# A change to a kernel

A Trainium2 kernel in Tile for eight cores. Each change is traced through the code before it is run; then its result is given, and at the end why.

## The inputs

From the reference program:

~~~python
kernel_name = 'mk_seq_postln_d2_jaxref_r8_6c1e16'
~~~

The reference program's inputs, by name, type and shape, before any split over the cores:

~~~text
L0_attn_x: bfloat16 [4, 512, 512]
L0_attn_A_log: bfloat16 [512, 16]
L0_attn_D: bfloat16 [512]
L0_attn_x_proj_w: bfloat16 [48, 512]
L0_attn_dt_proj_w: bfloat16 [512, 16]
L0_attn_dt_proj_b: bfloat16 [512]
L0_ffn_router_w: bfloat16 [512, 16]
L0_ffn_router_b: bfloat16 [16]
L0_ffn_router_bias: bfloat16 [16]
L0_ffn_ew1: bfloat16 [16, 512, 128]
L0_ffn_eb1: bfloat16 [16, 128]
L0_ffn_ew2: bfloat16 [16, 512, 128]
L0_ffn_eb2: bfloat16 [16, 128]
L0_ffn_ew3: bfloat16 [16, 128, 512]
L0_ffn_eb3: bfloat16 [16, 512]
L0_ffn_sw1: bfloat16 [512, 256]
L0_ffn_sb1: bfloat16 [256]
L0_ffn_sw2: bfloat16 [512, 256]
L0_ffn_sb2: bfloat16 [256]
L0_ffn_sw3: bfloat16 [256, 512]
L0_ffn_sb3: bfloat16 [512]
L1_attn_w_q: bfloat16 [512, 512]
L1_attn_w_k: bfloat16 [512, 512]
L1_attn_w_v: bfloat16 [512, 512]
L1_attn_w_o: bfloat16 [512, 512]
L1_ffn_w1: bfloat16 [1792, 512]
L1_ffn_w1_scale: bfloat16 [14, 4]
L1_ffn_w3: bfloat16 [1792, 512]
L1_ffn_w3_scale: bfloat16 [14, 4]
L1_ffn_w2: bfloat16 [512, 1792]
L1_ffn_w2_scale: bfloat16 [4, 14]
~~~

## The kernel

This version passes the check below. Parts that the changes do not touch are left out, as marked.

~~~python
import ml_dtypes
import numpy as np
import concourse.bass as bass
from concourse import mybir
from concourse.libnrt import PhysicalAddress, get_dma_mask_from_physical, logical_to_physical_core_id
F = mybir.dt.float32
B = mybir.dt.bfloat16
H = mybir.dt.float16
AL = mybir.AluOpType
AF = mybir.ActivationFunctionType
AX = mybir.AxisListType
PSUM = bass.MemoryType.PSUM
ET = mybir.EngineType
AB = ("core_a", "core_b")
ALLC = ("core_a", "core_b", "hbm")
GROUPS = [list(range(8))]
def input_shard_spec():
    return {
        "L0_attn_x": (AB, None, None),
        "L0_attn_A_log": ("hbm", None),
        "L0_attn_D": ("hbm",),
        "L0_attn_dt_proj_w": ("hbm", None),
        "L0_attn_dt_proj_b": ("hbm",),
        "L1_attn_w_q": (ALLC, None),
        "L1_attn_w_k": (ALLC, None),
        "L1_attn_w_v": (AB, "hbm"),
        "L1_attn_w_o": (AB, "hbm"),
        "L1_ffn_w1": ("hbm", AB),
        "L1_ffn_w1_scale": ("hbm", AB),
        "L1_ffn_w3": ("hbm", AB),
        "L1_ffn_w3_scale": ("hbm", AB),
        "L1_ffn_w2": (AB, "hbm"),
        "L1_ffn_w2_scale": (AB, "hbm"),
    }
def _peer(arm, f):
    r = arm.logical % 8
    ph = logical_to_physical_core_id(arm.logical - r + f(r), arm.node_id_4)
    pa = PhysicalAddress.from_phys(ph, node_id=arm.node_id_4)
    return r, pa, get_dma_mask_from_physical(int(arm) % 128, ph)
def kernel(tc, ins, outs):
    nc = tc.nc
# ... lines 42 to 52 left out
    with ExitStack() as ctx:
        P = ctx.enter_context(tc.tile_pool(name="persist", bufs=1))
        def sb(shape, dt=B, name=None, pool=P, **kw):
            return pool.tile(shape, dt, name=name, **kw)
# ... lines 57 to 59 left out
        idHt = sb([128, 128], H, "idH")
        nc.gpsimd.tensor_copy(idHt[:], ident)
        idH = idHt[:]
        tie = cst[:, 128:144]
        selH = cst[:, 145:273]
        ones_col = cst[:, 273:274]
        iot = cst[0:1, 274:290]
        indc = sb([128, 1], F, "indc")
        nc.vector.tensor_copy(indc[:], cst[:, 144:145])
        pid_v = nc.vector.partition_id()
        hb_v = pid_v % 2
        S1cm = tc.tile_pool(name="s1", bufs=1)
# ... lines 72 to 118 left out
        for q in range(4):
            s = slice(q * 4, q * 4 + 4)
            nc.sync.dma_start(out=ew1[:, s], in_=ins["L0_ffn_ew1"][s].rearrange("e (p k) i -> p e k i", k=4))
            nc.sync.dma_start(out=ew2[:, s], in_=ins["L0_ffn_ew2"][s].rearrange("e (p k) i -> p e k i", k=4))
        for a in range(2):
            cs = slice(a * 128, a * 128 + 128)
            nc.sync.dma_start(out=ew1[:, 16 + a], in_=ins["L0_ffn_sw1"][:, cs].rearrange("(p k) i -> p k i", k=4))
            nc.sync.dma_start(out=ew2[:, 16 + a], in_=ins["L0_ffn_sw2"][:, cs].rearrange("(p k) i -> p k i", k=4))
        ones_row = sb([1, 128], B, "ones_row")
        nc.vector.memset(ones_row[:], 1.0)
        nhalf = sb([128, 2], F, "nhalf")
        nc.gpsimd.memset(nhalf[:], -0.5)
        payA = sb([128, 1024], B, "payA")
        payF = sb([128, 2688], B, "payF")
        agA = sb([128, 8, 1024], B, "agA")
        agF = sb([128, 8, 2688], B, "agF")
        rbuf = sb([128, 2, 256], H, "rbuf")
        x2r = sb([128, 2, 4, 128], H, "x2r")
        gat = [sb([128, 8, 512], B, "gat%d" % i) for i in range(2)]
        for g in gat:
            nc.vector.memset(g[:].rearrange("p r d -> p (r d)").bitcast(F), 0.0)
        cc = ctx.enter_context(
            tc.collective(replica_groups=GROUPS, shared_outs=[agA[:], agF[:], rbuf[:], x2r[:], gat[0][:], gat[1][:]], sems=7)
        )
        vb = sb([128, 4, 256], H, "vb")
        x1n = sb([128, 2, 512], H, "x1n")
        def ln_stats(pieces, name, eps=1e-5):
            st = sb([128, 2, 2, 6], F, name + "_st")
            mv = sb([128, 2, 2], F, name + "_mv")
            rs = sb([128, 2], F, name + "_rs")
            for i in range(len(pieces[0])):
                for tb, pcs in enumerate(pieces):
                    nc.vector.bn_stats(out=st[:, tb, i, :], in_=pcs[i])
            for tb, pcs in enumerate(pieces):
                nc.vector.bn_aggr(out=mv[:, tb, :], in_=st[:, tb, 0 : len(pcs), :].rearrange("p a b -> p (a b)"))
            nc.vector.tensor_scalar(out=rs[:], in0=mv[:, :, 1], scalar1=eps, scalar2=None, op0=AL.add)
            nc.gpsimd.tensor_tensor(out=rs[:], in0=rs[:], in1=nhalf[:], op=AL.pow)
            return mv, rs
        def layernorm(vs, dst, name):
            for tb, v in enumerate(vs):
                st = sb([128, 6], F, "%s_st%d" % (name, tb))
                mv = sb([128, 2], F, "%s_mv%d" % (name, tb))
                rs = sb([128, 1], F, "%s_rs%d" % (name, tb))
                nc.vector.bn_stats(out=st[:], in_=v)
                nc.vector.bn_aggr(out=mv[:], in_=st[:])
                nc.vector.tensor_scalar(out=rs[:], in0=mv[:, 1:2], scalar1=1e-5, scalar2=None, op0=AL.add)
                nc.gpsimd.tensor_tensor(out=rs[:], in0=rs[:], in1=nhalf[:, 0:1], op=AL.pow)
                nc.vector.tensor_scalar(out=dst[:, tb, :], in0=v, scalar1=mv[:, 0:1], scalar2=rs[:], op0=AL.subtract, op1=AL.mult)
        with tc.tile_pool(name="ps1", bufs=1, space=PSUM) as PP:
            def tp_tile():
                return PP.tile([128, 1024], B, name="tp", tag="tp", bufs=2)
            xT = sb([128, 4, 512], B, "xT", S1)
            for t in range(4):
                tp = tp_tile()
                for k in range(4):
                    nc.tensor.transpose(tp[:, k * 128 : (k + 1) * 128], xt[:, t, k * 128 : (k + 1) * 128], ident)
                (nc.vector.tensor_copy if t % 2 == 0 else nc.scalar.copy)(
                    out=xT[:, :, t * 128 : (t + 1) * 128], in_=tp[:, 0:512].rearrange("p (k t) -> p k t", k=4)
                )
# ... lines 178 to 187 left out
            xps = PP.tile([128, 2, 512], F, name="xps", tag="bc", bufs=2)
            for t in range(4):
                for k in range(4):
                    nc.tensor.matmul(
                        xps[0:48, 0, t * 128 : (t + 1) * 128], wxT[:, k, :], xT[:, k, t * 128 : (t + 1) * 128],
                        start=(t == 0 and k == 0), stop=(t == 3 and k == 3), skip_group_check=True,
                    )
            xhi = sb([48, 512], H, "xhi", S1)
# ... lines 196 to 198 left out
            dtps = PP.tile([128, 2, 512], F, name="dtps", tag="bc", bufs=2)
# ... lines 200 to 219 left out
            acc = PP.tile([128, 4, 256], F, name="acc", tag="acc")
# ... lines 221 to 232 left out
            def outer(n):
                hc = S1.tile([128, 2, 512], H, name="hc", tag="hc", bufs=3)
                (nc.gpsimd if n in POOLHC else nc.vector).tensor_tensor(
                    out=hc[:], in0=hs[n][:], in1=cs[n][:, 1:2, :].to_broadcast([128, 2, 512]), op=AL.mult
                )
                for t in range(4):
                    for b in range(2):
                        nc.tensor.matmul(
                            acc[:, t, b * 128 : (b + 1) * 128], hc[:, b, t * 128 : (t + 1) * 128], idH,
                            start=False, stop=(n == 15 and t % 2 == 1 and b == 1), skip_group_check=True,
                        )
            sch = ctx.enter_context(ExitStack())
            sch.enter_context(tc.manual_schedule(engines={ET.DVE, ET.Pool}))
            for n in range(16):
# ... lines 247 to 249 left out
                bc = PP.tile([128, 2, 512], F, name="bc", tag="bc", bufs=2)
# ... lines 251 to 253 left out
                bcs = S1.tile([128, 2, 512], H, name="bcs", tag="bcs", bufs=5)
# ... lines 255 to 259 left out
                dBx = S1.tile([128, 2, 512], H, name="dBx", tag="dBx", bufs=4)
                (nc.gpsimd if n else nc.vector).tensor_tensor(out=dBx[:], in0=u[:], in1=bcs[:, 0:1, :].to_broadcast([128, 2, 512]), op=AL.mult)
                h = S1.tile([128, 2, 512], H, name="h", tag="h", bufs=4)
# ... lines 263 to 287 left out
                if n == 5:
                    inc = cc.remote_dma_broadcast_einops(agA[:], payA[:], remote_sem=cc.sems[0], repeat="R p f -> S p R f")
                    cc.wait_inc(cc.sems[0], inc, acquire=[agA[:]])
            outer(15)
            for hf in range(2):
                (nc.scalar.copy if hf else nc.vector.tensor_copy)(out=vb[:, hf * 2 : hf * 2 + 2, :], in_=acc[:, hf * 2 : hf * 2 + 2, :])
            for arm in tc.SwitchCoreId([ET.Pool]):
                r, pa, mask = _peer(arm, lambda r: r ^ 1)
                o = 2 - 2 * (r % 2)
                cc.remote_dma(rbuf[:], vb[:, o : o + 2, :], remote_sem=cc.sems[1], pid=pa.pnc, routing_id=pa.rid, dma_engine_mask=mask)
            cc.wait_inc(cc.sems[1], bin(mask).count("1"), acquire=[rbuf[:]])
            own = [vb[:, bass.ds(hb_v * 2 + tb, 1), :].rearrange("p a c -> p (a c)") for tb in range(2)]
            mv, rs = ln_stats([[own[tb], rbuf[:, tb, :]] for tb in range(2)], "ln1", 1e-5 / 4096)
# ... lines 301 to 314 left out
        def transpose_x(PPool, xn, dst, strided, tag="tpx"):
            for tb in range(2):
                tp = PPool.tile([128, 4, 128], H, name="tpx", tag=tag, bufs=2)
                for k in range(4):
                    src = xn[:, tb, :].rearrange("t (p k) -> t p k", k=4)[:, :, k] if strided else xn[:, tb, k * 128 : (k + 1) * 128]
                    nc.tensor.transpose(tp[:, k, :], src, idH)
                (nc.vector.tensor_copy if tb else nc.scalar.copy)(out=dst[:, :, tb * 128 : (tb + 1) * 128], in_=tp[:])
        Q0 = ctx.enter_context(tc.tile_pool(name="q0", bufs=1))
        x2n = sb([128, 2, 512], H, "x2n", Q0)
        x2T = sb([128, 2, 4, 128], H, "x2T", Q0)
        x3n = sb([128, 2, 512], H, "x3n", Q0)
        qkp = sb([128, 8, 1024], B, "qkp", Q0)
        with tc.tile_pool(name="m", bufs=1) as M, tc.tile_pool(name="psm", bufs=1, space=PSUM) as PP:
# ... lines 328 to 333 left out
            lg = PP.tile([128, 2, 16], F, name="lg", tag="gb", bufs=2)
# ... lines 335 to 338 left out
            mx = sb([128, 2], F, "mx", M)
# ... lines 340 to 369 left out
            for tb in range(2):
# ... lines 371 to 375 left out
                tp = PP.tile([128, 4, 128], H, name="tpx", tag="tpx", bufs=2)
                nc.tensor.transpose(tp[0:16, 0, :], gate[:, tb, :], idH)
                nc.vector.tensor_copy(out=gT[0:16, tb * 128 : (tb + 1) * 128], in_=tp[0:16, 0, :])
            yps = [PP.tile([128, 512], F, name="y%d" % tb, tag="y%d" % tb) for tb in range(2)]
# ... lines 380 to 392 left out
            inc = cc.remote_dma_broadcast_einops(agF[:], payF[:], remote_sem=cc.sems[2], repeat="R p f -> S p R f")
            cc.wait_inc(cc.sems[2], inc, acquire=[agF[:]])
            sch2.close()
            cps = PP.tile([128, 2, 256], F, name="gb", tag="gb", bufs=2)
# ... lines 397 to 407 left out
            nc.vector.max(out=vals[:, 8:16], in_=key[:])
            nc.vector.tensor_scalar(out=key[:], in0=vals[:], scalar1=0.5, scalar2=32.0, op0=AL.is_ge, op1=AL.mult)
            nc.vector.tensor_tensor(out=ids[:, 0:16], in0=key[:], in1=vals[:], op=AL.subtract)
            nc.vector.reduce_sum(out=nus[:], in_=used[:], axis=AX.X)
            nc.vector.tensor_copy(out=ids[:, 16:17], in_=nus[:])
            WORK = [ET.PE, ET.Activation, ET.DVE]
            def load_ids(lo, hi, top):
                _, v = nc.values_load_multi_w_load_instructions(ids[0:1, lo:hi], engines=WORK, min_val=0, max_val=top, skip_runtime_bounds_check_because="sorted expert numbers and their count lie in range by construction")
                return v
            def expert(e, last=False):
                static = isinstance(e, int)
                hps = PP.tile([128, 2, 256], F, name="hps", tag="hps", bufs=2)
                for w, W in enumerate((ew1, ew2)):
                    for k in range(4):
                        lhs = W[:, e, k, :] if static else W[:, bass.ds(e, 1), k, :].rearrange("p a i -> p (a i)")
                        nc.tensor.matmul(hps[:, w, :], lhs, x1T[:, k, :], start=(w == 0 and k == 0), stop=(w == 1 and k == 3), skip_group_check=True)
                if static:
                    b1, b2 = bcol[:, 32 + e - 16 : 33 + e - 16], bcol[:, 34 + e - 16 : 35 + e - 16]
                    w3 = ew3[:, e, :]
                else:
                    b1, b2 = bcol[:, bass.ds(e, 1)], bcol[:, bass.ds(e + 16, 1)]
                    w3 = ew3[:, bass.ds(e, 1), :].rearrange("p a o -> p (a o)")
                s = M.tile([128, 256], F, name="s", tag="s", bufs=3)
                nc.scalar.activation(out=s[:], in_=hps[:, 0, :], func=AF.Silu, bias=b1)
                hg = M.tile([128, 256], B if static else F, name="hg", tag="hg%d" % static, bufs=4)
                nc.vector.scalar_tensor_tensor(out=hg[:], in0=hps[:, 1, :], scalar=b2, in1=s[:], op0=AL.add, op1=AL.mult)
                if not static:
                    gbs = PP.tile([128, 2, 256], F, name="gb", tag="gb", bufs=2)
                    nc.tensor.matmul(gbs[:, 0, :], idH[0:16, bass.ds(e, 1)].to_broadcast([16, 128]), gT[0:16, :], start=True, stop=True)
                    hg2 = M.tile([128, 256], B, name="hg2", tag="hg2", bufs=4)
                    nc.vector.tensor_tensor(out=hg2[:], in0=gbs[:, 0, :], in1=hg[:], op=AL.mult)
                    hg = hg2
                for tb in range(2):
                    nc.tensor.matmul(yps[tb][:], hg[:, tb * 128 : (tb + 1) * 128], w3, start=False, stop=last)
            expert(16)
            expert(17)
            (nused,) = load_ids(16, 17, 16)
            for e in load_ids(0, 6, 15):
                expert(e)
            with tc.If(nused > 6):
                for e in load_ids(6, 10, 15):
                    expert(e)
                with tc.If(nused > 10):
                    for e in load_ids(10, 16, 15):
                        expert(e)
            for tb in range(2):
                nc.tensor.matmul(yps[tb][:], gT[:, tb * 128 : (tb + 1) * 128], eb3x[:], start=False, stop=True)
            layernorm([yps[tb][:] for tb in range(2)], x2n, "ln2")
        agVO = agA[:].rearrange("p (m s2) f -> p m s2 f", s2=2)
        with tc.tile_pool(name="a", bufs=1) as A, tc.tile_pool(name="psa", bufs=1, space=PSUM) as PP:
            for tb in range(2):
                tp = PP.tile([128, 4, 128], H, name="tpx", tag="po", bufs=2)
                for k in range(4):
                    nc.tensor.transpose(tp[:, k, :], x2n[:, tb, k * 128 : (k + 1) * 128], idH)
                (nc.vector.tensor_copy if tb else nc.scalar.copy)(out=x2T[:, tb], in_=tp[:])
                for arm in tc.SwitchCoreId([ET.Pool]):
                    r, pa, mask = _peer(arm, lambda r: r ^ 1)
                    cc.remote_dma(
                        x2r[:, tb].rearrange("p k t -> p (k t)"), x2T[:, tb].rearrange("p k t -> p (k t)"), remote_sem=cc.sems[3 + 3 * tb],
                        pid=pa.pnc, routing_id=pa.rid, dma_engine_mask=mask,
                    )
                cc.wait_inc(cc.sems[3 + 3 * tb], bin(mask).count("1"), acquire=[x2r[:, tb]])
            Va = sb([128, 4, 32, 17], H, "Va", A)
            nc.gpsimd.memset(Va[:, :, :, 16:17], 1.0)
            at = sb([128, 2, 512], H, "at", A)
            aT = sb([128, 4, 256], H, "aT", A)
            shf = sb([128, 1], F, "shf", A)
            nc.gpsimd.memset(shf[:], 70.0)
            rcpall = sb([128, 8, 8], F, "rcpall", A)
            warm = sb([128, 1], F, "warm", A)
            Ks, Qp, Qa, pos, pts, sq = {}, {}, {}, {}, {}, {}
            def bank(tag="prj"):
                return PP.tile([128, 512], F, name="prj", tag=tag, bufs=2 if tag == "po" else 1)
            def proj_q(g, ps, act=False):
                for k in range(4):
                    nc.tensor.matmul(ps, qkp[:, g, k * 128 : (k + 1) * 128], x2T[:, :, k, :], start=(k == 0), stop=(k == 3))
                Qp[g] = A.tile([128, 256], H, name="Qp", tag="Qp", bufs=4)
                if act:
                    nc.scalar.mul(out=Qp[g][:], in_=ps, mul=0.25)
                else:
                    nc.vector.tensor_scalar(out=Qp[g][:], in0=ps, scalar1=0.25, scalar2=None, op0=AL.mult)
            def squares(g, act=False):
                sq[g] = A.tile([128, 768], B, name="sq", tag="sq", bufs=3)
                if act:
                    nc.scalar.activation(out=sq[g][:, 256:768], in_=Ks[g][:], func=AF.Square)
                else:
                    nc.gpsimd.tensor_tensor(out=sq[g][:, 256:768], in0=Ks[g][:], in1=Ks[g][:], op=AL.mult)
                nc.gpsimd.tensor_tensor(out=sq[g][:, 0:256], in0=Qp[g][:], in1=Qp[g][:], op=AL.mult)
            def proj_k(g, ps, parts=(0, 1)):
                for s in parts:
                    for k in range(4):
                        nc.tensor.matmul(ps[:, s * 256 : (s + 1) * 256], qkp[:, g, 512 + k * 128 : 640 + k * 128], (x2T, x2r)[s][:, :, k, :], start=(s == 0 and k == 0), stop=(s == 1 and k == 3), skip_group_check=True)
                if 1 not in parts:
                    return
                Ks[g] = A.tile([128, 512], H, name="Ks", tag="Ks", bufs=5)
                nc.vector.tensor_scalar(out=Ks[g][:], in0=ps, scalar1=indc[:], scalar2=None, op0=AL.add)
            bds = {}
            def bound_a(g):
                nk, nq = bank(), bank("mx")
                nc.tensor.matmul(nk[:], selH, sq[g][:, 256:768], start=True, stop=True)
                nc.tensor.matmul(nq[:, 0:256], selH, sq[g][:, 0:256], start=True, stop=True)
                km = A.tile([128, 1], F, name="km", tag="km", bufs=2)
                nc.vector.tensor_reduce(out=km[:], in_=nk[:], axis=AX.X, op=AL.max)
                bds[g] = A.tile([128, 256], F, name="bd", tag="bd", bufs=2)
                nc.vector.tensor_scalar(out=bds[g][:], in0=nq[:, 0:256], scalar1=km[:], scalar2=1.02, op0=AL.mult, op1=AL.mult)
            def bound_b(g):
                rt = A.tile([128, 256], mybir.dt.int32, name="rt", tag="rt", bufs=2)
                nc.vector.tensor_scalar(out=rt[:], in0=bds[g][:].bitcast(mybir.dt.int32), scalar1=0.5, scalar2=532676608.0, op0=AL.mult, op1=AL.add)
                q = A.tile([128, 256], H, name="Qa", tag="Qa", bufs=4)
                nc.vector.tensor_tensor(out=q[:], in0=Qp[g][:], in1=rt[:].bitcast(F), op=AL.subtract)
                Qa[2 * g], Qa[2 * g + 1] = q[:, 0:128], q[:, 128:256]
            def maxpass(g):
                mps = bank()
                for qb in range(2):
                    nm = A.tile([128, 128], H, name="negm", tag="negm", bufs=2)
                    nc.vector.memset(nm[:], 0.0)
                    for j in range(4):
                        sp = bank("mx")
                        pr = slice(32 * j, 32 * j + 32)
                        nc.tensor.matmul(sp[:], Qp[g][pr, qb * 128 : (qb + 1) * 128], Ks[g][pr, :], start=True, stop=True)
                        nc.vector.tensor_reduce(out=nm[:, 32 * j + 16 : 32 * j + 17], in_=sp[:], axis=AX.X, op=AL.max, negate=True)
                    nc.tensor.matmul(mps[:, qb * 128 : (qb + 1) * 128], nm[:], idH, start=(qb == 0), stop=(qb == 1), skip_group_check=True)
                q = A.tile([128, 256], H, name="Qa", tag="Qa", bufs=4)
                nc.vector.tensor_tensor(out=q[:], in0=mps[:, 0:256], in1=Qp[g][:], op=AL.add)
                Qa[2 * g], Qa[2 * g + 1] = q[:, 0:128], q[:, 128:256]
            def soft(u, s, bias=0.0):
                g = u // 2
                sT = PP.tile([128, 2, 4, 128], F, name="sT", tag="sT", bufs=2)
                for kb in range(4):
                    for jj in range(2):
                        j = 2 * s + jj
                        pr = slice(32 * j, 32 * j + 32)
                        nc.tensor.matmul(sT[:, jj, kb, :], Ks[g][pr, kb * 128 : (kb + 1) * 128], Qa[u][pr, :], start=(kb == 0), stop=(kb == 3), skip_group_check=True)
                pts[u, s] = A.tile([128, 2, 4, 128], B, name="pt", tag="pt", bufs=3)
                nc.scalar.activation(out=pts[u, s][:], in_=sT[:], func=AF.Exp, bias=bias)
            def pv(u, s):
                g, qb = u // 2, u % 2
                if qb == 0 and s == 0:
                    pos[g] = PP.tile([128, 2, 4, 32], F, name="po", tag="po", bufs=2)
                for jj in range(2):
                    j = 2 * s + jj
                    for kb in range(4):
                        nc.tensor.matmul(
                            pos[g][:, qb, j, 0:17], pts[u, s][:, jj, kb, :], Va[:, kb, g * 4 + j, :],
                            start=(qb == 0 and j == 0 and kb == 0), stop=(qb == 1 and j == 3 and kb == 3), skip_group_check=True,
                        )
            def norm(g):
                po = pos[g]
                rcp = rcpall[:, g, :].rearrange("p (q j) -> p q j", q=2)
                nc.vector.reciprocal(out=rcp, in_=po[:, :, :, 16])
                nc.vector.tensor_tensor(
                    out=at[:, :, g * 64 : (g + 1) * 64].rearrange("p q (j c) -> p q j c", c=16), in0=po[:, :, :, 0:16],
                    in1=rcp.unsqueeze(3).to_broadcast([128, 2, 4, 16]), op=AL.mult,
                )
            def feat(k):
                tp = PP.tile([128, 2, 128], H, name="tpo", tag="mx", bufs=1)
                for tb in range(2):
                    nc.tensor.transpose(tp[:, tb, :], at[:, tb, k * 128 : (k + 1) * 128], idH)
                nc.vector.tensor_copy(out=aT[:, k, :].rearrange("p (t c) -> p t c", t=2), in_=tp[:])
            def project_out(name):
                vps = []
                for tb in range(2):
                    ps = bank("po")
                    nc.tensor.matmul(ps[:], idH, x2n[:, tb, :], start=True, stop=False)
                    for k in range(4):
                        o = 768 + (k % 2) * 128
                        nc.tensor.matmul(ps[:], aT[:, k, tb * 128 : (tb + 1) * 128], agVO[:, :, k // 2, o : o + 128], start=False, stop=(k == 3))
                    vps.append(ps[:])
                layernorm(vps, x3n, name)
            with tc.manual_schedule(engines={ET.PE, ET.Activation, ET.DVE}):
                nc.scalar.activation(out=warm[:], in_=shf[:], func=AF.Exp, scale=0.0)
                def proj_v(kp):
                    ps = PP.tile([128, 2, 512], F, name="sT", tag="sT", bufs=2)
                    xx = (x2T, x2r)[kp]
                    for k2 in range(2):
                        for d in range(4):
                            o = 512 + (d % 2) * 128
                            nc.tensor.matmul(ps[:, k2, :], xx[:, k2, d, :], agVO[:, :, d // 2, o : o + 128], start=(d == 0), stop=(d == 3))
                    nc.scalar.copy(out=Va[:, 2 * kp : 2 * kp + 2, :, 0:16], in_=ps[:].rearrange("p k (h c) -> p k h c", c=16))
                kps = {0: bank("po"), 1: bank("po")}
                proj_q(0, bank()[:, 0:256], True)
                proj_k(0, kps[0][:], (0,))
                proj_q(1, bank("mx")[:, 0:256], True)
                proj_k(1, kps[1][:], (0,))
                proj_q(2, bank()[:, 0:256], True)
                proj_k(0, kps[0][:], (1,))
                squares(0, True)
                proj_k(1, kps[1][:], (1,))
                proj_v(0)
                bound_a(0)
                bound_b(0)
                squares(1, True)
                proj_k(2, bank("po")[:])
                squares(2, True)
                proj_v(1)
                bound_a(1)
                bound_b(1)
                for u in range(16):
                    g = u // 2
                    more = g + 3 < 8
                    soft(u, 0, shf[:])
                    if u:
                        pv(u - 1, 1)
                    if u and u % 2 == 0:
                        norm(g - 1)
                        if g + 1 < 8:
                            bound_b(g + 1)
                    if more and u % 2 == 0:
                        kps[g] = bank("prj" if u else "po")
                        proj_k(g + 3, kps[g][:], (0,))
                    if more and u % 2 == 1:
                        proj_q(g + 3, bank("mx")[:, 0:256])
                        squares(g + 3)
                    soft(u, 1, shf[:])
                    if more and u % 2 == 0:
                        proj_k(g + 3, kps[g][:], (1,))
                    pv(u, 0)
                    if u in (6, 10, 14):
                        feat((u - 6) // 4)
                    if u % 2 == 1 and g + 2 < 8:
                        bound_a(g + 2)
                pv(15, 1)
                norm(7)
                feat(3)
            okm = sb([128, 64], F, "okm", A)
            okl = sb([128, 1], F, "okl", A)
            okb = sb([128, 1], B, "okb", A)
            oki = sb([1, 1], mybir.dt.int32, "oki", A)
            rall = rcpall[:].rearrange("p a b -> p (a b)")
            nc.vector.tensor_scalar(out=okm[:], in0=rall, scalar1=1e28, scalar2=None, op0=AL.is_le)
            nc.vector.scalar_tensor_tensor(out=okm[:], in0=rall, scalar=1e-33, in1=okm[:], op0=AL.is_ge, op1=AL.mult)
            nc.vector.tensor_reduce(out=okl[:], in_=okm[:], axis=AX.X, op=AL.min)
            nc.vector.tensor_copy(out=okb[:], in_=okl[:])
            okp = bank()
            nc.tensor.matmul(okp[0:1, 0:1], okb[:], ones_col, start=True, stop=True)
            nc.vector.tensor_copy(out=oki[:], in_=okp[0:1, 0:1])
            project_out("ln3")
            safe = nc.values_load(oki[0:1, 0:1], engines=[ET.PE, ET.Activation, ET.DVE, ET.Pool, ET.SP], min_val=0, max_val=128)
            with tc.If(safe < 128):
                for g in range(8):
                    proj_k(g, bank()[:])
                    proj_q(g, bank()[:, 0:256])
                    maxpass(g)
                    for u in (2 * g, 2 * g + 1):
                        for s in range(2):
                            soft(u, s)
                            pv(u, s)
                    norm(g)
                for k in range(4):
                    feat(k)
                project_out("ln3b")
        with tc.tile_pool(name="f", bufs=1) as Fp, tc.tile_pool(name="psf", bufs=1, space=PSUM) as PP:
            x3T = sb([128, 4, 256], H, "x3T", Fp)
            transpose_x(PP, x3n, x3T, False)
            hT = sb([128, 14, 256], B, "hT", Fp)
            yps = [PP.tile([128, 512], F, name="fy%d" % tb, tag="y%d" % tb) for tb in range(2)]
            ag2 = agF[:].rearrange("p (m s2) f -> p m s2 f", s2=2)
            for n in range(14):
                hps = PP.tile([128, 2, 256], F, name="hps", tag="hps", bufs=4)
                for w in range(2):
                    for k in range(4):
                        o = w * 896 + (n % 7) * 128
                        nc.tensor.matmul(hps[:, w, :], agF[:, 2 * k + n // 7, o : o + 128], x3T[:, k, :], start=(w == 0 and k == 0), stop=(w == 1 and k == 3), skip_group_check=True)
                s = Fp.tile([128, 256], F, name="s", tag="s", bufs=3)
                nc.scalar.activation(out=s[:], in_=hps[:, 0, :], func=AF.Silu)
                nc.vector.tensor_tensor(out=hT[:, n, :], in0=hps[:, 1, :], in1=s[:], op=AL.mult)
            o4 = sb([128, 2, 512], B, "o4", Fp)
            for tb in range(2):
                nc.tensor.matmul(yps[tb][:], idH, x3n[:, tb, :], start=True, stop=False)
                for n in range(14):
                    o = 1792 + (n % 7) * 128
                    nc.tensor.matmul(yps[tb][:], hT[:, n, tb * 128 : (tb + 1) * 128], ag2[:, :, n // 7, o : o + 128], start=False, stop=(n == 13))
            layernorm([yps[tb][:] for tb in range(2)], o4, "ln4")
            for tb in range(2):
                for arm in tc.SwitchCoreId([ET.Pool]):
                    base = arm.logical - arm.logical % 8
                    phys = [logical_to_physical_core_id(base + i, arm.node_id_4) for i in range(8)]
                    masks = [get_dma_mask_from_physical(phys[i] % 128, phys[0]) for i in range(8)]
                    r = arm.logical % 8
                    if r:
                        pa = PhysicalAddress.from_phys(phys[0], node_id=arm.node_id_4)
                        cc.remote_dma(gat[tb][:, r, :], o4[:, tb, :], remote_sem=cc.sems[4 + tb], pid=pa.pnc, routing_id=pa.rid, dma_engine_mask=masks[r])
                    else:
                        nc.gpsimd.tensor_copy(gat[tb][:, 0, :], o4[:, tb, :])
                        cc.wait_inc(cc.sems[4 + tb], sum(bin(m).count("1") for m in masks[1:]), acquire=[gat[tb][:, 1:8, :]])
                for q in range(4):
                    (nc.sync, nc.scalar)[q % 2].dma_start(
                        out=out[q].rearrange("(r t p) d -> t p r d", r=2, t=2)[tb],
                        in_=gat[tb][:, 2 * q : 2 * q + 2, :],
                    )
~~~

## The check

Each version is built for the chip and then run in the instruction-level simulator with its race detector on. The run must end, and the outputs must be finite and agree with the reference within bounds. A version can fail by a data race, a semaphore race, a deadlock, NaN or inf, wrong values, a read of memory that it has not written, or a refusal by the build. The simulator fills memory that was never written with NaN and refuses most reads of bytes that still belong to an earlier tile. Tile gives a tile its slot at its first write; tiles of one tag take their slots in the order in which the code first writes them, while other ready work may be reordered; a deadlock over slots is found when the kernel is built.

## Change 1, to the kernel above

~~~diff
--- before.py
+++ after.py
@@ -14,6 +14,9 @@
 AB = ("core_a", "core_b")
 ALLC = ("core_a", "core_b", "hbm")
 GROUPS = [list(range(8))]
+KG = ((0,), (1, 2), (3, 4), (5, 6, 7))
+KSH = ((1, 256), (2, 258), (2, 258), (3, 258))
+KLOC = {g: (m, i) for m, gs in enumerate(KG) for i, g in enumerate(gs)}
 def input_shard_spec():
     return {
         "L0_attn_x": (AB, None, None),
@@ -133,12 +136,13 @@
         agA = sb([128, 8, 1024], B, "agA")
         agF = sb([128, 8, 2688], B, "agF")
         rbuf = sb([128, 2, 256], H, "rbuf")
-        x2r = sb([128, 2, 4, 128], H, "x2r")
+        KR = [sb([128, n, w], H, "KR%d" % m) for m, (n, w) in enumerate(KSH)]
+        VR = sb([128, 2, 32, 17], H, "VR")
         gat = [sb([128, 8, 512], B, "gat%d" % i) for i in range(2)]
         for g in gat:
             nc.vector.memset(g[:].rearrange("p r d -> p (r d)").bitcast(F), 0.0)
         cc = ctx.enter_context(
-            tc.collective(replica_groups=GROUPS, shared_outs=[agA[:], agF[:], rbuf[:], x2r[:], gat[0][:], gat[1][:]], sems=7)
+            tc.collective(replica_groups=GROUPS, shared_outs=[agA[:], agF[:], rbuf[:], VR[:], gat[0][:], gat[1][:]] + [t[:] for t in KR], sems=10)
         )
         vb = sb([128, 4, 256], H, "vb")
         x1n = sb([128, 2, 512], H, "x1n")
@@ -460,15 +464,9 @@
                 for k in range(4):
                     nc.tensor.transpose(tp[:, k, :], x2n[:, tb, k * 128 : (k + 1) * 128], idH)
                 (nc.vector.tensor_copy if tb else nc.scalar.copy)(out=x2T[:, tb], in_=tp[:])
-                for arm in tc.SwitchCoreId([ET.Pool]):
-                    r, pa, mask = _peer(arm, lambda r: r ^ 1)
-                    cc.remote_dma(
-                        x2r[:, tb].rearrange("p k t -> p (k t)"), x2T[:, tb].rearrange("p k t -> p (k t)"), remote_sem=cc.sems[3 + 3 * tb],
-                        pid=pa.pnc, routing_id=pa.rid, dma_engine_mask=mask,
-                    )
-                cc.wait_inc(cc.sems[3 + 3 * tb], bin(mask).count("1"), acquire=[x2r[:, tb]])
-            Va = sb([128, 4, 32, 17], H, "Va", A)
-            nc.gpsimd.memset(Va[:, :, :, 16:17], 1.0)
+            KO = [sb([128, n, w], H, "KO%d" % m, A) for m, (n, w) in enumerate(KSH)]
+            VO = sb([128, 2, 32, 17], H, "VO", A)
+            nc.gpsimd.memset(VO[:, :, :, 16:17], 1.0)
             at = sb([128, 2, 512], H, "at", A)
             aT = sb([128, 4, 256], H, "aT", A)
             shf = sb([128, 1], F, "shf", A)
@@ -478,6 +476,16 @@
             Ks, Qp, Qa, pos, pts, sq = {}, {}, {}, {}, {}, {}
             def bank(tag="prj"):
                 return PP.tile([128, 512], F, name="prj", tag=tag, bufs=2 if tag == "po" else 1)
+            def pair_send(dst, src, sem):
+                for arm in tc.SwitchCoreId([ET.Pool]):
+                    r, pa, mask = _peer(arm, lambda r: r ^ 1)
+                    cc.remote_dma(dst, src, remote_sem=cc.sems[sem], pid=pa.pnc, routing_id=pa.rid, dma_engine_mask=mask)
+                cc.wait_inc(cc.sems[sem], bin(mask).count("1"), acquire=[dst])
+            def send_k(m):
+                pair_send(KR[m][:].rearrange("p a c -> p (a c)"), KO[m][:].rearrange("p a c -> p (a c)"), (3, 6, 7, 8)[m])
+            def keys(g, kb, pr=slice(0, 128)):
+                m, i = KLOC[g]
+                return (KO, KR)[kb // 2][m][pr, i, (kb % 2) * 128 : (kb % 2) * 128 + 128]
             def proj_q(g, ps, act=False):
                 for k in range(4):
                     nc.tensor.matmul(ps, qkp[:, g, k * 128 : (k + 1) * 128], x2T[:, :, k, :], start=(k == 0), stop=(k == 3))
@@ -486,33 +494,51 @@
                     nc.scalar.mul(out=Qp[g][:], in_=ps, mul=0.25)
                 else:
                     nc.vector.tensor_scalar(out=Qp[g][:], in0=ps, scalar1=0.25, scalar2=None, op0=AL.mult)
-            def squares(g, act=False):
-                sq[g] = A.tile([128, 768], B, name="sq", tag="sq", bufs=3)
+            def square_q(g, act=False):
+                sq[g] = A.tile([128, 256], B, name="sqq", tag="sqq", bufs=3)
                 if act:
-                    nc.scalar.activation(out=sq[g][:, 256:768], in_=Ks[g][:], func=AF.Square)
+                    nc.scalar.activation(out=sq[g][:], in_=Qp[g][:], func=AF.Square)
                 else:
-                    nc.gpsimd.tensor_tensor(out=sq[g][:, 256:768], in0=Ks[g][:], in1=Ks[g][:], op=AL.mult)
-                nc.gpsimd.tensor_tensor(out=sq[g][:, 0:256], in0=Qp[g][:], in1=Qp[g][:], op=AL.mult)
-            def proj_k(g, ps, parts=(0, 1)):
-                for s in parts:
+                    nc.gpsimd.tensor_tensor(out=sq[g][:], in0=Qp[g][:], in1=Qp[g][:], op=AL.mult)
+            def proj_k(gs, ps):
+                for i, g in enumerate(gs):
                     for k in range(4):
-                        nc.tensor.matmul(ps[:, s * 256 : (s + 1) * 256], qkp[:, g, 512 + k * 128 : 640 + k * 128], (x2T, x2r)[s][:, :, k, :], start=(s == 0 and k == 0), stop=(s == 1 and k == 3), skip_group_check=True)
-                if 1 not in parts:
-                    return
-                Ks[g] = A.tile([128, 512], H, name="Ks", tag="Ks", bufs=5)
-                nc.vector.tensor_scalar(out=Ks[g][:], in0=ps, scalar1=indc[:], scalar2=None, op0=AL.add)
-            bds = {}
-            def bound_a(g):
-                nk, nq = bank(), bank("mx")
-                nc.tensor.matmul(nk[:], selH, sq[g][:, 256:768], start=True, stop=True)
-                nc.tensor.matmul(nq[:, 0:256], selH, sq[g][:, 0:256], start=True, stop=True)
+                        nc.tensor.matmul(
+                            ps[:, i * 256 : (i + 1) * 256], qkp[:, g, 512 + k * 128 : 640 + k * 128], x2T[:, :, k, :],
+                            start=(i == 0 and k == 0), stop=(i == len(gs) - 1 and k == 3), skip_group_check=True,
+                        )
+            def own(gs):
+                m, i = KLOC[gs[0]]
+                return KO[m][:, i : i + len(gs), 0:256]
+            def evac_k(gs, ps):
+                nc.vector.tensor_scalar(out=own(gs), in0=ps[:, 0 : 256 * len(gs)].rearrange("p (i c) -> p i c", c=256), scalar1=indc[:], scalar2=None, op0=AL.add)
+            def square_k(src, n, act=False):
+                t = A.tile([128, 512], B, name="sqk", tag="sqk", bufs=3)
+                o = t[:, 0 : 256 * n].rearrange("p (i c) -> p i c", c=256)
+                if act:
+                    nc.scalar.activation(out=o, in_=src, func=AF.Square)
+                else:
+                    nc.gpsimd.tensor_tensor(out=o, in0=src, in1=src, op=AL.mult)
+                return t[:, 0 : 256 * n]
+            def norms_k(sqt, dst, ps):
+                n = sqt.shape[1]
+                nc.tensor.matmul(ps[:, 0:n], selH, sqt, start=True, stop=True)
+                nc.vector.tensor_reduce(out=dst, in_=ps[:, 0:n].rearrange("p (i c) -> p i c", c=256), axis=AX.X, op=AL.max)
+            def kmax(gs, T=None):
+                m, i = KLOC[gs[0]]
+                return (T or KO)[m][:].bitcast(F)[:, i : i + len(gs), 128]
+            km0 = sb([128, 2], F, "km0", A)
+            def bound(g, nq=None):
+                if nq is None:
+                    nq = bank("mx")[:, 0:256]
+                    nc.tensor.matmul(nq, selH, sq[g][:], start=True, stop=True)
                 km = A.tile([128, 1], F, name="km", tag="km", bufs=2)
-                nc.vector.tensor_reduce(out=km[:], in_=nk[:], axis=AX.X, op=AL.max)
-                bds[g] = A.tile([128, 256], F, name="bd", tag="bd", bufs=2)
-                nc.vector.tensor_scalar(out=bds[g][:], in0=nq[:, 0:256], scalar1=km[:], scalar2=1.02, op0=AL.mult, op1=AL.mult)
-            def bound_b(g):
+                pair = (kmax((g,)), kmax((g,), KR)) if g else (km0[:, 0:1], km0[:, 1:2])
+                nc.vector.tensor_tensor(out=km[:], in0=pair[0], in1=pair[1], op=AL.max)
+                bd = A.tile([128, 256], F, name="bd", tag="bd", bufs=2)
+                nc.vector.tensor_scalar(out=bd[:], in0=nq, scalar1=km[:], scalar2=1.02, op0=AL.mult, op1=AL.mult)
                 rt = A.tile([128, 256], mybir.dt.int32, name="rt", tag="rt", bufs=2)
-                nc.vector.tensor_scalar(out=rt[:], in0=bds[g][:].bitcast(mybir.dt.int32), scalar1=0.5, scalar2=532676608.0, op0=AL.mult, op1=AL.add)
+                nc.vector.tensor_scalar(out=rt[:], in0=bd[:].bitcast(mybir.dt.int32), scalar1=0.5, scalar2=532676608.0, op0=AL.mult, op1=AL.add)
                 q = A.tile([128, 256], H, name="Qa", tag="Qa", bufs=4)
                 nc.vector.tensor_tensor(out=q[:], in0=Qp[g][:], in1=rt[:].bitcast(F), op=AL.subtract)
                 Qa[2 * g], Qa[2 * g + 1] = q[:, 0:128], q[:, 128:256]
@@ -524,7 +550,8 @@
                     for j in range(4):
                         sp = bank("mx")
                         pr = slice(32 * j, 32 * j + 32)
-                        nc.tensor.matmul(sp[:], Qp[g][pr, qb * 128 : (qb + 1) * 128], Ks[g][pr, :], start=True, stop=True)
+                        for kb in range(4):
+                            nc.tensor.matmul(sp[:, kb * 128 : (kb + 1) * 128], Qp[g][pr, qb * 128 : (qb + 1) * 128], keys(g, kb, pr), start=(kb == 0), stop=(kb == 3), skip_group_check=True)
                         nc.vector.tensor_reduce(out=nm[:, 32 * j + 16 : 32 * j + 17], in_=sp[:], axis=AX.X, op=AL.max, negate=True)
                     nc.tensor.matmul(mps[:, qb * 128 : (qb + 1) * 128], nm[:], idH, start=(qb == 0), stop=(qb == 1), skip_group_check=True)
                 q = A.tile([128, 256], H, name="Qa", tag="Qa", bufs=4)
@@ -537,7 +564,7 @@
                     for jj in range(2):
                         j = 2 * s + jj
                         pr = slice(32 * j, 32 * j + 32)
-                        nc.tensor.matmul(sT[:, jj, kb, :], Ks[g][pr, kb * 128 : (kb + 1) * 128], Qa[u][pr, :], start=(kb == 0), stop=(kb == 3), skip_group_check=True)
+                        nc.tensor.matmul(sT[:, jj, kb, :], keys(g, kb, pr), Qa[u][pr, :], start=(kb == 0), stop=(kb == 3), skip_group_check=True)
                 pts[u, s] = A.tile([128, 2, 4, 128], B, name="pt", tag="pt", bufs=3)
                 nc.scalar.activation(out=pts[u, s][:], in_=sT[:], func=AF.Exp, bias=bias)
             def pv(u, s):
@@ -548,7 +575,7 @@
                     j = 2 * s + jj
                     for kb in range(4):
                         nc.tensor.matmul(
-                            pos[g][:, qb, j, 0:17], pts[u, s][:, jj, kb, :], Va[:, kb, g * 4 + j, :],
+                            pos[g][:, qb, j, 0:17], pts[u, s][:, jj, kb, :], (VO, VR)[kb // 2][:, kb % 2, g * 4 + j, :],
                             start=(qb == 0 and j == 0 and kb == 0), stop=(qb == 1 and j == 3 and kb == 3), skip_group_check=True,
                         )
             def norm(g):
@@ -574,60 +601,69 @@
                         nc.tensor.matmul(ps[:], aT[:, k, tb * 128 : (tb + 1) * 128], agVO[:, :, k // 2, o : o + 128], start=False, stop=(k == 3))
                     vps.append(ps[:])
                 layernorm(vps, x3n, name)
-            with tc.manual_schedule(engines={ET.PE, ET.Activation, ET.DVE}):
+            with tc.manual_schedule(engines={ET.PE, ET.Activation, ET.DVE, ET.Pool}):
                 nc.scalar.activation(out=warm[:], in_=shf[:], func=AF.Exp, scale=0.0)
-                def proj_v(kp):
-                    ps = PP.tile([128, 2, 512], F, name="sT", tag="sT", bufs=2)
-                    xx = (x2T, x2r)[kp]
-                    for k2 in range(2):
-                        for d in range(4):
-                            o = 512 + (d % 2) * 128
-                            nc.tensor.matmul(ps[:, k2, :], xx[:, k2, d, :], agVO[:, :, d // 2, o : o + 128], start=(d == 0), stop=(d == 3))
-                    nc.scalar.copy(out=Va[:, 2 * kp : 2 * kp + 2, :, 0:16], in_=ps[:].rearrange("p k (h c) -> p k h c", c=16))
-                kps = {0: bank("po"), 1: bank("po")}
+                ps = bank("po")
+                proj_k((0,), ps)
+                evac_k((0,), ps)
+                send_k(0)
                 proj_q(0, bank()[:, 0:256], True)
-                proj_k(0, kps[0][:], (0,))
-                proj_q(1, bank("mx")[:, 0:256], True)
-                proj_k(1, kps[1][:], (0,))
-                proj_q(2, bank()[:, 0:256], True)
-                proj_k(0, kps[0][:], (1,))
-                squares(0, True)
-                proj_k(1, kps[1][:], (1,))
-                proj_v(0)
-                bound_a(0)
-                bound_b(0)
-                squares(1, True)
-                proj_k(2, bank("po")[:])
-                squares(2, True)
-                proj_v(1)
-                bound_a(1)
-                bound_b(1)
-                for u in range(16):
-                    g = u // 2
-                    more = g + 3 < 8
-                    soft(u, 0, shf[:])
-                    if u:
-                        pv(u - 1, 1)
-                    if u and u % 2 == 0:
+                ps = bank("po")
+                proj_k((1, 2), ps)
+                evac_k((1, 2), ps)
+                so = square_k(own((0,)), 1, True)
+                square_q(0, True)
+                s12 = square_k(own((1, 2)), 2, True)
+                ps = PP.tile([128, 2, 512], F, name="sT", tag="sT", bufs=2)
+                for k2 in range(2):
+                    for d in range(4):
+                        o = 512 + (d % 2) * 128
+                        nc.tensor.matmul(ps[:, k2, :], x2T[:, k2, d, :], agVO[:, :, d // 2, o : o + 128], start=(d == 0), stop=(d == 3))
+                nc.scalar.copy(out=VO[:, :, :, 0:16], in_=ps[:].rearrange("p k (h c) -> p k h c", c=16))
+                pair_send(VR[:].rearrange("p a h c -> p (a h c)"), VO[:].rearrange("p a h c -> p (a h c)"), 9)
+                nq0 = bank("mx")
+                norms_k(so, km0[:, 0:1], nq0)
+                nc.tensor.matmul(nq0[:, 256:512], selH, sq[0][:], start=True, stop=True)
+                norms_k(s12, kmax((1, 2)), bank("po"))
+                send_k(1)
+                proj_q(1, bank()[:, 0:256])
+                square_q(1)
+                sr = square_k(KR[0][:], 1, True)
+                norms_k(sr, km0[:, 1:2], bank("po"))
+                bound(0, nq0[:, 256:512])
+                for k in range(34):
+                    g, r = k // 4, k % 4
+                    if k < 32:
+                        soft(k // 2, k % 2, shf[:])
+                    if k > 1:
+                        pv((k - 2) // 2, k % 2)
+                    if r == 0 and g + 2 < 8:
+                        proj_q(g + 2, bank()[:, 0:256])
+                        square_q(g + 2)
+                    if r == 1 and g:
                         norm(g - 1)
-                        if g + 1 < 8:
-                            bound_b(g + 1)
-                    if more and u % 2 == 0:
-                        kps[g] = bank("prj" if u else "po")
-                        proj_k(g + 3, kps[g][:], (0,))
-                    if more and u % 2 == 1:
-                        proj_q(g + 3, bank("mx")[:, 0:256])
-                        squares(g + 3)
-                    soft(u, 1, shf[:])
-                    if more and u % 2 == 0:
-                        proj_k(g + 3, kps[g][:], (1,))
-                    pv(u, 0)
-                    if u in (6, 10, 14):
-                        feat((u - 6) // 4)
-                    if u % 2 == 1 and g + 2 < 8:
-                        bound_a(g + 2)
-                pv(15, 1)
-                norm(7)
+                    if r == 1 and g + 1 < 8:
+                        bound(g + 1)
+                    if k in (2, 6):
+                        gs, ps = ((3, 4), (5, 6))[k // 6], bank()
+                        proj_k(gs, ps)
+                        evac_k(gs, ps)
+                        sk = square_k(own(gs), 2)
+                    if k == 10:
+                        ps = bank()
+                        proj_k((7,), ps)
+                        evac_k((7,), ps)
+                        s7 = square_k(own((7,)), 1)
+                    if k == 5:
+                        norms_k(sk, kmax((3, 4)), bank("mx"))
+                        send_k(2)
+                    if k == 9:
+                        norms_k(sk, kmax((5, 6)), bank("mx"))
+                    if k == 13:
+                        norms_k(s7, kmax((7,)), bank("mx"))
+                        send_k(3)
+                    if k in (11, 19, 27):
+                        feat(k // 8 - 1)
                 feat(3)
             okm = sb([128, 64], F, "okm", A)
             okl = sb([128, 1], F, "okl", A)
@@ -645,7 +681,6 @@
             safe = nc.values_load(oki[0:1, 0:1], engines=[ET.PE, ET.Activation, ET.DVE, ET.Pool, ET.SP], min_val=0, max_val=128)
             with tc.If(safe < 128):
                 for g in range(8):
-                    proj_k(g, bank()[:])
                     proj_q(g, bank()[:, 0:256])
                     maxpass(g)
                     for u in (2 * g, 2 * g + 1):
~~~

### Trace

1. Hunks in order.
- `KG`, `KSH`, `KLOC`: key groups (0), (1,2), (3,4), (5,6,7), with row widths 256 or 258 fp16.
- `x2r` goes; persistent `KR[0..3]` and `VR` come, go into `shared_outs`, and sems become 10.
- The x2T exchange on sems 3 and 6 goes; `Va` becomes `VO`; `KO` is new in pool A.
- `pair_send`, `send_k`, `keys`: sems 3, 6, 7, 8, 9.
- `squares` is split into `square_q` (tag sqq) and `square_k` (sqk); `proj_k`, `evac_k`, `norms_k`, `kmax`, `km0` and `bound` replace the old helpers and use banks po, prj, mx.
- `maxpass`, `soft` and `pv` read `keys` and `VO`/`VR`.
- Pool joins the manual schedule; the loop becomes 34 trips.
- The fallback drops its `proj_k`.

2. Names. Printed uses of `x2r`, `Va`, `Ks`, `bound_a`, `bound_b` and `kps` are all replaced. `def own(gs)` rebinds the earlier list `own`, but that list was last read in the layer norm `ln1`, which runs earlier. The Python `k` of the 34-trip loop is not disturbed by helpers, which have their own `k`.

3. Shapes. `KO[1]` is [128,2,258] fp16; bitcast to fp32 gives [128,2,129], and index 128 is fp16 columns 256:258. A row is 516 bytes, a multiple of 4, so the fp32 view is element-aligned. `kmax((1,2))` is [128,2] and the reduce of [128,2,256] over X is [128,2]. For g=7, `KLOC` gives (3,2), so `own((7,))` is `KO[3][:, 2:3, 0:256]`. `keys(6,3)` is `KR[3][:,1,128:256]`. All are in bounds.

4. Is every sent byte written before its send? `KO[0]` has width 256 and `evac_k((0,), ps)` fills it. `KO[1]`: columns 0:256 by `evac_k((1, 2), ps)`, 256:258 by `norms_k(s12, kmax((1, 2)), ...)`, then `send_k(1)`. `KO[2]`: evac at k=2, maxima at k=5, then `send_k(2)`. `KO[3]`: groups 5, 6 at k=6 and k=9, group 7 at k=10 and k=13, then `send_k(3)`. `VO`: column 16 by the memset, 0:16 by the scalar copy, then the send. No NaN goes over the wire.

5. Is every received byte waited for before use? The block removed one send and wait per tb on sems 3 and 6 with `acquire=[x2r[:, tb]]`, and no reader of that data remains. Each new transfer has its own wait with `acquire=[dst]`. `KR[0]` is first read by `sr`, after `send_k(0)`. `KR[1]` is read at k=1, `VR` in pv at k=2. `KR[2]` by `bound(3)` at k=9 (sent k=5); `KR[3]` by `bound(5)` at k=17 (sent k=13). The first `soft` for group 5 is at k=20.

6. Semaphores. Indices are 0, 1, 2 as before, 3, 6, 7, 8 for K, 9 for V, 4 and 5 for `gat`: ten, equal to `sems=10`. Each carries one transfer per peer, so no increment of another transfer can meet a wait. This matches the Trainium skill's DMA page, which wants one semaphore per in-flight slot.

7. Can Pool, now in written order, hang? Its list is send 0 and wait, send V and wait, send 1 and wait, `square_q(1)`, `square_q(2)`, `sk` (3,4), `square_q(3)`, send 2, and so on. Each send precedes its wait, and both peers run the same list. Send V needs ACT's copy of VO; ACT before that does `Qp[0]`, `so`, `square_q(0)` and `s12`, needing only PE and DVE work on local x2T. Send 1 needs the DVE reduce of s12, placed before any read of `KR`. `sr` needs wait 0, already past. No cycle appears.

8. Slots. po (2): K0, K1/2, norms of s12, norms of sr, then `pos[0]`. The third needs K0's evac, which DVE performs first. prj (1), inside the manual schedule: q0, q1, q2, K3/4, q3, K5/6, q4, K7, q5, q6, q7; every evacuation is issued before the next first write. At k=5 mx serves `bound(2)` and then norms of (3,4), with the DVE reader in between. sqk (3): `sk` takes the slot of `so`, consumed before the loop. pt (3): `soft` at k takes the slot of k-3, read by pv in trip k-1. sT (2): its slot from k-2 is freed by that exp.

9. PSUM bits. `nq0`: the first matmul writes columns 0:256, start and stop; the second starts at 256:512 in the same bank. The first group is finished, so clearing bits loses nothing. The DVE reduce reads the bank in between; Tile serializes same-bank accesses of two engines. In `proj_k` with two groups only i=0,k=0 starts; the PSUM page says later matmuls onto clear bits overwrite, so columns 256:512 come out right. `maxpass` starts at kb=0 only, over disjoint columns, by the same rule.

10. Loop ends. k=2 gives pv(0,0), k=3 pv(0,1), k=33 pv(15,1). `norm(g-1)` at k=5 follows pv(1,1), and k=33 gives norm(7) after pv(15,1). `feat` at k=11, 19, 27 needs groups up to 1, 3, 5, normalised at k=9, 17, 25. `proj_q(g+2)` runs at r=0, so sq exists before `bound(g+2)` four or more trips later. sk is reassigned at k=6 after its k=5 use.

11. Values. Own keys fill kb 0,1 and the peer's kb 2,3; `VO`/`VR` split the same way, so key and value order agree. The bound takes the max of both halves, as the old reduce over 512 did. The peer's key max was taken from its own fp16 keys, which are the same bytes sent. The ones column of V arrives in `VR`.

12. Engine legality. Gpsimd squares read and write SBUF only; PSUM is read by DVE and ACT. The reduce output is fp32 in SBUF. Fallback: `KO` in pool A and the persistent `KR` stay live, so dropping `proj_k` leaves the keys intact.

13. Up to the end of pool A, the source of a send used to be persistent or in Q0; now `KO` and `VO` lie in A, and pool f may reuse the bytes. Could x3T overwrite a send source still being read? The own wait shows the peer's data arrived, not that the local read ended. Tile's release depends on all accessors, and the remote DMA names `KO` as its source operand; how it tracks a remote send's local end is not printed. The last sends sit at k=13, twenty trips before the end. It stays a small open risk.

14. Space. Persistent loses 2048 B and gains 4124 + 2176, so it grows 4252 B. A changes: Va 4352 to VO 2176, Ks 5120 to KO 4124, sq 4608 to 1536 + 3072, so it shrinks by about 3.1 KB. The S1 tiles are largely unprinted, so the total cannot be formed.

15. Weighing. No certain fault was found. The riskiest new access is PE's read of `KR`/`VR`, closed by `cc.wait_inc(..., acquire=[dst])`. Residual risks are persistent space during the first phase and the sends from pool A. The forecast is a pass.

Verdict before the run: it passes the check (chance of passing: 73 in 100).

### Result

The version produced NaN or inf.

~~~text
concourse.bass_interp.WorkerFailure: Worker process crashed during simulation: 2 (exit code 1), 8 (exit code 1)
Worker 2 raised bass_rust.NonfiniteError: KO2_1752 has 2 nan elements, 0.0030281007751937986%
(The other workers' errors are in this exception's `raised`, and on stderr.)
~~~

## Trying a fix

The shown error, worker 2's, finds 2 NaN in `KO2`, or 0.0030281 %. That is 2 of 66048 = 128 x 2 x 258, the whole fp16 tile, which only `send_k(2)` names as one operand. Worker 8's error is not printed. Unwritten columns are not the cause. `evac_k` fills 0:256 and `norms_k` stores each fp32 maximum over 256:258 through `kmax`. The low half of a finite fp32 number is arbitrary bits; with five exponent bits set and a nonzero fraction it reads as fp16 NaN. The line `KO = [sb([128, n, w], H, ...` makes the send read it so. The repair must transport both kinds of data under a finite view. Fp32 does: its exponent is all ones only when the upper fp16 key is itself non-finite. Declaring `KO` and `KR` fp32, with fp16 views for keys, also mends `KO1` and `KO3`.

~~~diff
--- before.py
+++ after.py
@@ -16,5 +16,5 @@
 GROUPS = [list(range(8))]
 KG = ((0,), (1, 2), (3, 4), (5, 6, 7))
-KSH = ((1, 256), (2, 258), (2, 258), (3, 258))
+KSH = ((1, 128), (2, 129), (2, 129), (3, 129))
 KLOC = {g: (m, i) for m, gs in enumerate(KG) for i, g in enumerate(gs)}
 def input_shard_spec():
@@ -137,5 +137,5 @@
         agF = sb([128, 8, 2688], B, "agF")
         rbuf = sb([128, 2, 256], H, "rbuf")
-        KR = [sb([128, n, w], H, "KR%d" % m) for m, (n, w) in enumerate(KSH)]
+        KR = [sb([128, n, w], F, "KR%d" % m) for m, (n, w) in enumerate(KSH)]
         VR = sb([128, 2, 32, 17], H, "VR")
         gat = [sb([128, 8, 512], B, "gat%d" % i) for i in range(2)]
@@ -465,5 +465,5 @@
                     nc.tensor.transpose(tp[:, k, :], x2n[:, tb, k * 128 : (k + 1) * 128], idH)
                 (nc.vector.tensor_copy if tb else nc.scalar.copy)(out=x2T[:, tb], in_=tp[:])
-            KO = [sb([128, n, w], H, "KO%d" % m, A) for m, (n, w) in enumerate(KSH)]
+            KO = [sb([128, n, w], F, "KO%d" % m, A) for m, (n, w) in enumerate(KSH)]
             VO = sb([128, 2, 32, 17], H, "VO", A)
             nc.gpsimd.memset(VO[:, :, :, 16:17], 1.0)
@@ -486,5 +486,5 @@
             def keys(g, kb, pr=slice(0, 128)):
                 m, i = KLOC[g]
-                return (KO, KR)[kb // 2][m][pr, i, (kb % 2) * 128 : (kb % 2) * 128 + 128]
+                return (KO, KR)[kb // 2][m][:].bitcast(H)[pr, i, (kb % 2) * 128 : (kb % 2) * 128 + 128]
             def proj_q(g, ps, act=False):
                 for k in range(4):
@@ -510,5 +510,5 @@
             def own(gs):
                 m, i = KLOC[gs[0]]
-                return KO[m][:, i : i + len(gs), 0:256]
+                return KO[m][:].bitcast(H)[:, i : i + len(gs), 0:256]
             def evac_k(gs, ps):
                 nc.vector.tensor_scalar(out=own(gs), in0=ps[:, 0 : 256 * len(gs)].rearrange("p (i c) -> p i c", c=256), scalar1=indc[:], scalar2=None, op0=AL.add)
@@ -527,5 +527,5 @@
             def kmax(gs, T=None):
                 m, i = KLOC[gs[0]]
-                return (T or KO)[m][:].bitcast(F)[:, i : i + len(gs), 128]
+                return (T or KO)[m][:, i : i + len(gs), 128]
             km0 = sb([128, 2], F, "km0", A)
             def bound(g, nq=None):
@@ -629,5 +629,5 @@
                 proj_q(1, bank()[:, 0:256])
                 square_q(1)
-                sr = square_k(KR[0][:], 1, True)
+                sr = square_k(KR[0][:].bitcast(H), 1, True)
                 norms_k(sr, km0[:, 1:2], bank("po"))
                 bound(0, nq0[:, 256:512])
~~~

The sends now read fp32 words: a stored maximum is finite, and a pair of finite fp16 keys cannot form an fp32 NaN or infinity. Byte counts stay 512 or 516 per row, so space, offsets and semaphores are unchanged. The new risk is the narrowing fp32-to-fp16 view, since the printed code shows only widening and same-width ones. The first fault may also hide a race in the later part of the kernel. Neither outweighs the exact match with the message. Chance of passing: 81 in 100.

The patched version passed the check.

The run confirms that the NaN was a matter of the view: with `KO` and `KR` declared fp32 and the keys read through `.bitcast(H)`, the check passes, and the narrowing view is accepted. The patched version was not run on a chip. It stores and sends the same bytes at the same offsets, so it quiets the check rather than altering a result. It gives up no overlap and no part of the change. `KO1` and `KO3` share the mend, but no run tested them alone.

## Why change 1 failed

The rule that decides the case is that finiteness was counted in the dtype under which the operand is named, not in the view that wrote the bytes. The high half of a maximum looks like an fp16 NaN or infinity only from about 2^121; the low half can do so at any size. Before the change the maxima stayed in `km`, a separate fp32 tile that was never sent.

Only the checker objects. On a chip the send has one dtype on both sides and copies bytes, and `bound` reads them back as fp32.

The trace in hindsight. Step 4 went wrong, and step 3 missed the cause. What step 3 says of the alignment and bounds of the fp32 view is true, but it did not test under which dtype the tile is sent. Step 4 concluded "No NaN goes over the wire" from the fact that every byte had been written, without asking under which dtype the bytes leave. The code printed both: `kmax` writes through `.bitcast(F)`, and `send_k` passes `KO[m][:].rearrange("p a c -> p (a c)")` with no bitcast.

Step 7 also treats `cc.wait_inc` as something that Pool executes in line ("wait 0, already past"). By default it executes nothing; this core's later reads and writes of the acquired buffers wait. Its conclusion rests on the `acquire=[dst]` reads instead, which step 5 names.

Step 13's open risk about send sources in pool A applies equally to the patched version, which keeps that layout; no run showed it as a fault.

To carry over. When a change packs values of one dtype into a tile declared with another and sends or reads the whole tile, check every bit pattern under the dtype of the view that sends or reads it, since the finiteness test here counted by that and not by the view that wrote the bytes.
